# Work moved between the GpSimd and Vector engines in the first projection and the expert splits, with the start-up order rearranged

A Trainium2 kernel in raw Bass, reviewed for correctness before it was run.

## The reference

~~~python
import numpy as np
import jax
import jax.numpy as jnp
def _softmax(x, axis=-1):
    return jax.nn.softmax(x, axis=axis)
def _gelu(x):
    return jax.nn.gelu(x, approximate=True)
def _silu(x):
    return jax.nn.silu(x)
def _sigmoid(x):
    return jax.nn.sigmoid(x)
def _layernorm(x, axis=-1, eps=1e-05):
    m = jnp.mean(x, axis=axis, keepdims=True)
    v = jnp.var(x, axis=axis, keepdims=True)
    return (x - m) / jnp.sqrt(v + eps)
def _scatter_add(tgt, idx, src, axis=0):
    return tgt.at[idx].add(src)
def _segment_sum(src, seg, n):
    return jax.ops.segment_sum(src, seg, n)
kernel_name = 'mk_perceiver_d1_seqx_r2_68bc5c'
def setup_inputs(seed: int=0):
    np.random.seed(seed)
    _w = jnp.asarray
    def _rec_inputs():
        import jax
        import jax.numpy as jnp
        _rk = jax.random.key(seed)
        x = -0.000125 + 0.9999 * jax.random.normal(jax.random.fold_in(_rk, 1), (8, 64, 512), jnp.float32)
        _lenS = 64 - jax.random.randint(jax.random.fold_in(_rk, 7), (8,), 0, max(1, 64 // 4) + 1, jnp.int32)
        _lenS2 = 1601 - jax.random.randint(jax.random.fold_in(_rk, 8), (8,), 0, max(1, 1601 // 4) + 1, jnp.int32)
        _ctx_1024P = jax.random.normal(jax.random.fold_in(_rk, 11), (8, 16, 512), jnp.float32)
        _ctx_1024c = jax.random.dirichlet(jax.random.fold_in(_rk, 511), 0.3 * jnp.ones((16,), jnp.float32), (8, 1601))
        _ctx_1024t = jnp.einsum('bsk,bkd->bsd', _ctx_1024c, _ctx_1024P)
        _ctx_1024t = _ctx_1024t * jax.lax.rsqrt(jnp.mean(jnp.square(_ctx_1024t)) + 1e-12) * 0.953939
        ctx_1024 = -1.52775e-05 + 0.999936 * (_ctx_1024t + 0.3 * jax.random.normal(jax.random.fold_in(_rk, 611), (8, 1601, 512), jnp.float32))
        return (x, ctx_1024)
    x, ctx_1024 = _rec_inputs()
    def _L0_xattn_setup():
        import jax, jax.numpy as jnp
        import numpy as np
        B, LP, LQ, H = (16, 1024, 1024, 512)
        key = jax.random.key(seed)
        k1, k2, k3 = jax.random.split(key, 3)
        proj_p = jax.random.normal(k1, (B, LP, H), dtype=jnp.float32)
        proj_q = jax.random.normal(k2, (B, LQ, H), dtype=jnp.float32)
        W = jax.random.normal(k3, (H, H), dtype=jnp.float32) * (1.0 / np.sqrt(H))
        b = jnp.zeros((H,), dtype=jnp.float32)
        return {'proj_p': proj_p, 'proj_q': proj_q, 'W': W, 'b': b}
    _L0_xattn_all = _L0_xattn_setup()
    _L0_xattn_in = {k: v for k, v in _L0_xattn_all.items() if k in ('W', 'b')}
    del _L0_xattn_all
    def _L0_attn_setup():
        import jax, jax.numpy as jnp
        import numpy as np
        B, S, D, H, DH, FF = (2, 2048, 512, 16, 64, 2048)
        def _ln(x, g, b):
            m = x.mean(-1, keepdims=True)
            v = ((x - m) ** 2).mean(-1, keepdims=True)
            return (x - m) * jax.lax.rsqrt(v + 1e-05) * g + b
        def _phi(x, proj):
            return jax.nn.elu(x @ proj) + 1.0
        key = jax.random.key(seed)
        ks = jax.random.split(key, 10)
        s = 0.02
        return {'x': jax.random.normal(ks[0], (B, S, D), jnp.float32), 'wq': jax.random.normal(ks[1], (D, H * DH), jnp.float32) * s, 'wk': jax.random.normal(ks[2], (D, H * DH), jnp.float32) * s, 'wv': jax.random.normal(ks[3], (D, H * DH), jnp.float32) * s, 'wo': jax.random.normal(ks[4], (H * DH, D), jnp.float32) * s, 'proj': jax.random.normal(ks[5], (DH, DH), jnp.float32) / np.sqrt(DH).astype(np.float32), 'w1': jax.random.normal(ks[6], (D, FF), jnp.float32) * s, 'b1': jnp.zeros((FF,), jnp.float32), 'w2': jax.random.normal(ks[7], (FF, D), jnp.float32) * s, 'b2': jnp.zeros((D,), jnp.float32), 'g1': jnp.ones((D,), jnp.float32), 'beta1': jnp.zeros((D,), jnp.float32), 'g2': jnp.ones((D,), jnp.float32), 'beta2': jnp.zeros((D,), jnp.float32)}
    _L0_attn_all = _L0_attn_setup()
    _L0_attn_in = {k: v for k, v in _L0_attn_all.items() if k in ('wq', 'wk', 'wv', 'wo', 'proj', 'w1', 'b1', 'w2', 'b2', 'g1', 'beta1', 'g2', 'beta2')}
    del _L0_attn_all
    def _L0_ffn_setup():
        import jax, jax.numpy as jnp
        import numpy as np
        B, S, H, F, E, K = (4, 1024, 512, 1024, 8, 2)
        key = jax.random.key(seed)
        k0, k1, k2, k3, k4 = jax.random.split(key, 5)
        return {'hidden_states': jax.random.normal(k0, (B, S, H), dtype=jnp.float32), 'w_router': jax.random.normal(k1, (H, E), dtype=jnp.float32) * 0.02, 'w0': jax.random.normal(k2, (E, H, F), dtype=jnp.float32) * 0.02, 'w1': jax.random.normal(k3, (E, H, F), dtype=jnp.float32) * 0.02, 'wo': jax.random.normal(k4, (E, F, H), dtype=jnp.float32) * 0.02}
    _L0_ffn_all = _L0_ffn_setup()
    _L0_ffn_in = {k: v for k, v in _L0_ffn_all.items() if k in ('w_router', 'w0', 'w1', 'wo')}
    del _L0_ffn_all
    return {'x': x, 'ctx_1024': ctx_1024, 'L0_xattn_W': _L0_xattn_in['W'], 'L0_xattn_b': _L0_xattn_in['b'], 'L0_attn_wq': _L0_attn_in['wq'], 'L0_attn_wk': _L0_attn_in['wk'], 'L0_attn_wv': _L0_attn_in['wv'], 'L0_attn_wo': _L0_attn_in['wo'], 'L0_attn_proj': _L0_attn_in['proj'], 'L0_attn_w1': _L0_attn_in['w1'], 'L0_attn_b1': _L0_attn_in['b1'], 'L0_attn_w2': _L0_attn_in['w2'], 'L0_attn_b2': _L0_attn_in['b2'], 'L0_attn_g1': _L0_attn_in['g1'], 'L0_attn_beta1': _L0_attn_in['beta1'], 'L0_attn_g2': _L0_attn_in['g2'], 'L0_attn_beta2': _L0_attn_in['beta2'], 'L0_ffn_w_router': _L0_ffn_in['w_router'], 'L0_ffn_w0': _L0_ffn_in['w0'], 'L0_ffn_w1': _L0_ffn_in['w1'], 'L0_ffn_wo': _L0_ffn_in['wo']}
def reference(x, ctx_1024, L0_xattn_W, L0_xattn_b, L0_attn_wq, L0_attn_wk, L0_attn_wv, L0_attn_wo, L0_attn_proj, L0_attn_w1, L0_attn_b1, L0_attn_w2, L0_attn_b2, L0_attn_g1, L0_attn_beta1, L0_attn_g2, L0_attn_beta2, L0_ffn_w_router, L0_ffn_w0, L0_ffn_w1, L0_ffn_wo):
    import jax
    import jax.numpy as jnp
    def _L0_xattn_ref(proj_p, proj_q, W, b):
        import jax, jax.numpy as jnp
        import numpy as np
        B, LP, LQ, H = (16, 1024, 1024, 512)
        trans_q = jnp.einsum('bqh,oh->bqo', proj_q, W) + b
        att_weights = jnp.einsum('bph,bqh->bpq', proj_p, trans_q)
        att_norm = jax.nn.softmax(att_weights, axis=-1)
        att_vec = jnp.einsum('bpq,bqh->bph', att_norm, proj_q)
        out = jax.nn.relu(jnp.einsum('bph,oh->bpo', att_vec, W) + b)
        return out
    def _L0_attn_ref(x, wq, wk, wv, wo, proj, w1, b1, w2, b2, g1, beta1, g2, beta2):
        import jax, jax.numpy as jnp
        import numpy as np
        B, S, D, H, DH, FF = (2, 2048, 512, 16, 64, 2048)
        def _ln(x, g, b):
            m = x.mean(-1, keepdims=True)
            v = ((x - m) ** 2).mean(-1, keepdims=True)
            return (x - m) * jax.lax.rsqrt(v + 1e-05) * g + b
        def _phi(x, proj):
            return jax.nn.elu(x @ proj) + 1.0
        b, s, d = x.shape
        h = _ln(x, g1, beta1)
        q = _phi((h @ wq).reshape(b, s, H, DH), proj)
        k = _phi((h @ wk).reshape(b, s, H, DH), proj)
        v = (h @ wv).reshape(b, s, H, DH)
        qs = jnp.moveaxis(q, 1, 0)
        ks_ = jnp.moveaxis(k, 1, 0)
        vs = jnp.moveaxis(v, 1, 0)
        def step(carry, qkv_t):
            kv, ksum = carry
            q_t, k_t, v_t = qkv_t
            kv = kv + k_t[..., :, None] * v_t[..., None, :]
            ksum = ksum + k_t
            num = jnp.einsum('bhd,bhde->bhe', q_t, kv)
            den = jnp.einsum('bhd,bhd->bh', q_t, ksum) + 1e-06
            return ((kv, ksum), num / den[..., None])
        kv0 = jnp.zeros((b, H, DH, DH), x.dtype)
        ks0 = jnp.zeros((b, H, DH), x.dtype)
        _, outs = jax.lax.scan(step, (kv0, ks0), (qs, ks_, vs))
        attn = jnp.moveaxis(outs, 0, 1).reshape(b, s, H * DH) @ wo
        x = x + attn
        h2 = _ln(x, g2, beta2)
        x = x + (jax.nn.gelu(h2 @ w1 + b1, approximate=False) @ w2 + b2)
        return x
    def _L0_ffn_ref(hidden_states, w_router, w0, w1, wo):
        import jax, jax.numpy as jnp
        import numpy as np
        B, S, H, F, E, K = (4, 1024, 512, 1024, 8, 2)
        b, s, h = hidden_states.shape
        e = w_router.shape[1]
        x = hidden_states.reshape(-1, h)
        t = x.shape[0]
        router_logits = x @ w_router
        top_w, top_i = jax.lax.top_k(router_logits, K)
        top_w = jax.nn.softmax(top_w.astype(jnp.float32), axis=-1).astype(x.dtype)
        gating = jnp.zeros((t, e), dtype=x.dtype).at[jnp.arange(t)[:, None], top_i].add(top_w)
        out = jnp.zeros_like(x)
        for ei in range(e):
            hmid = jax.nn.silu(x @ w0[ei]) * (x @ w1[ei])
            out = out + gating[:, ei:ei + 1] * (hmid @ wo[ei])
        return out.reshape(b, s, h)
    x = x + _L0_xattn_ref(_layernorm(x, axis=-1), ctx_1024, L0_xattn_W, L0_xattn_b)
    x = x + _L0_attn_ref(_layernorm(x, axis=-1), L0_attn_wq, L0_attn_wk, L0_attn_wv, L0_attn_wo, L0_attn_proj, L0_attn_w1, L0_attn_b1, L0_attn_w2, L0_attn_b2, L0_attn_g1, L0_attn_beta1, L0_attn_g2, L0_attn_beta2)
    x = x + _L0_ffn_ref(_layernorm(x, axis=-1), L0_ffn_w_router, L0_ffn_w0, L0_ffn_w1, L0_ffn_wo)
    return x
_drawn_inputs = setup_inputs
def setup_inputs(seed=0):
    import zlib
    import numpy as np
    out = dict(_drawn_inputs(seed))
    spreads = {'L0_xattn_b': (0.0, 0.1),
     'L0_attn_b1': (0.0, 0.349),
     'L0_attn_b2': (0.0, 0.1),
     'L0_attn_g1': (1.0, 0.6),
     'L0_attn_beta1': (0.0, 0.685),
     'L0_attn_g2': (1.0, 0.6),
     'L0_attn_beta2': (0.0, 0.771)}
    factors = {'L0_attn_wq': 8.0,
     'L0_attn_wk': 8.0,
     'L0_attn_proj': 8.0,
     'L0_ffn_w_router': 3.094,
     'L0_ffn_w0': 2.766,
     'L0_ffn_w1': 2.708,
     'L0_ffn_wo': 2.71}
    for name, (base, spread) in spreads.items():
        noise = np.random.default_rng([zlib.crc32(name.encode()), seed]).standard_normal(out[name].shape)
        drawn = base * np.exp(spread * noise) if base else spread * noise
        out[name] = jnp.asarray(drawn.astype(out[name].dtype))
    for name, factor in factors.items():
        out[name] = (out[name] * factor).astype(out[name].dtype)
    return out
~~~

## The kernel before

This version passed the check below.

Parts that the change does not touch are left out, as marked.

~~~python
import concourse.bass as bass
from concourse import mybir
from contextlib import ExitStack
def perceiver_block(nc, ins, out):
    f32, f32r = mybir.dt.float32, mybir.dt.float32r
    ACT = mybir.ActivationFunctionType
    ALU = mybir.AluOpType
    AX = mybir.AxisListType
    P = 128
    B, S, D = ins["x"].shape
    KEYS = ins["ctx_1024"].shape[1]
    NT = B * S // P
    KD = D // P
    CH = 4
    FULL = KEYS // P
    NC = FULL // CH + 1
    REM = KEYS - FULL * P
    REMP = REM + REM % 2
    NKT = FULL + 1
    assert FULL % CH == 0 and REM > 0
    EPS = 1e-5
    H, DH = 16, 64
    HD = H * DH
    FF = ins["L0_attn_w1"].shape[1]
    E, _, FE = ins["L0_ffn_w0"].shape
    OV = 7
    NB = E + OV
    RING = 3
    CR = 6
    G = FULL + 1
    NG_ALL = B * G
    AHEAD = 3
# ... lines 33 to 36 left out
    with ExitStack() as ctx:
        def sb(name, shape, dt=f32, scope=ctx):
            return scope.enter_context(nc.sbuf_tensor(name, shape, dt))
        def sem(name):
            return ctx.enter_context(nc.semaphore(name))
        bank = [ctx.enter_context(nc.psum_tensor(f"bank{i}", [P, 512], f32)) for i in range(8)]
# ... lines 43 to 170 left out
        xs = nc.dram_tensor("slots_x", [(NB + 1) * P, D], f32).ap()
        ys = nc.dram_tensor("slots_y", [NB * P, D], f32).ap()
        x_loaded = [sem(f"x_loaded{t}") for t in range(NT)]
        W_loaded = [sem(f"W_loaded{k}") for k in range(KD)]
        b_loaded = sem("b_loaded")
        ctx_loaded = [[sem(f"ctx_loaded{p}_{c}") for c in range(NC)] for p in range(2)]
        pads_zeroed = sem("pads_zeroed")
        const_ready = sem("const_ready")
        dve_step, pool_step = sem("dve_step"), sem("pool_step")
        var_ready, rstd_ready, pn_ready = sem("var_ready"), sem("rstd_ready"), sem("pn_ready")
        pnT_done, pnT_hi_ready, pnT_lo_ready = sem("pnT_done"), sem("pnT_hi_ready"), sem("pnT_lo_ready")
        W_hi_ready, W_lo_ready = sem("W_hi_ready"), sem("W_lo_ready")
        pwT_done, pw_hi_ready, pw_lo_ready = sem("pwT_done"), sem("pw_hi_ready"), sem("pw_lo_ready")
        pb_done, pb_ready = sem("pb_done"), sem("pb_ready")
        t_done, t_hi, t_lo = sem("t_done"), sem("t_hi"), sem("t_lo")
        s_step, s_low, s_ready = sem("s_step"), sem("s_low"), sem("s_ready")
        max_ready, exp_done, rinv_ready = sem("max_ready"), sem("exp_done"), sem("rinv_ready")
        pt_done, pt_hi, pt_lo = sem("pt_done"), sem("pt_hi"), sem("pt_lo")
        nat_hi_ready, nat_lo_ready = sem("nat_hi_ready"), sem("nat_lo_ready")
        v_step, pv_low_ready, av_sum = sem("v_step"), sem("pv_low_ready"), sem("av_sum")
        avt_done = sem("avt_done")
# ... lines 192 to 227 left out
        UNITS = [unit(f"L0_attn_{n}", half) for n in ("wq", "wk", "wv") for half in range(2)]
# ... lines 229 to 231 left out
        NU = len(UNITS)
        USED = [(z_done, 4 * (u + 1)) for u in range(4)] + [(v_done, NT), (v_done, 2 * NT), (ao_done, NT), (ao_done, NT)]
        for i in range(FF // 512):
            USED += [(up_done, 4 * (i + 1)), (dn_done, 4 * (i + 1))]
        def upper(u):
            return w_hi_ready[u % RING], u // RING + 1
        def lower(u):
            return w_lo_ready[u % RING], u // RING + 1
        POOL_WEIGHTS = range(1, 9)
        EU = 6
        POOL_UNITS = (4, 5)
        def expert_unit(e, j):
            w = ins["L0_ffn_" + ("w0", "w1", "w0", "w1", "wo", "wo")[j]]
            w = w[bass.ds(e, 1), :, :].rearrange("o (k p) n -> p (o k) n", p=P)
            return w[:, KD * (j - 4):KD * (j - 3), :] if j >= 4 else w[:, :, 512 * (j // 2):512 * (j // 2 + 1)]
        def turn_of(e, j):
            before = len(range(j, NU, RING)) if j < RING else 0
            return before + e + 1
        def expert_blocks(engine, e):
            most = NB - 1 if isinstance(e, int) else NB - 2
            return [engine.value_load(blocks[0:1, i, bass.ds(e, 1)], min_val=0, max_val=most) for i in range(2)]
        TB = [bank[0], bank[1], bank[2]]
        SB = [bank[3], bank[4]]
        PB = bank[5]
        VB = [bank[6], bank[7]]
        PT_SPLIT = [(0, 8), (8, NKT)]
# ... lines 258 to 269 left out
        def _(sp):
            def load_ctx(b, c):
                src = ins["ctx_1024"][b]
                if c < NC - 1:
                    src = src[0:FULL * P, :].rearrange("(p j) d -> p j d", j=FULL)[:, CH * c:CH * (c + 1), :]
                    dst = raw[b % 2][:, CH * c:CH * (c + 1), :]
                else:
                    src, dst = src[FULL * P:KEYS, :], raw[b % 2][0:REM, FULL, :]
                sp.dma_start(dst, src).then_inc(ctx_loaded[b % 2][c], 16)
            for t in range(NT):
                sp.dma_start(xt[:, t, :], x_v[:, t, :]).then_inc(x_loaded[t], 16)
            load_ctx(0, 0)
            for k in range(KD):
                sp.dma_start(Wn[:, k, :], ins["L0_xattn_W"][k * P:(k + 1) * P, :]).then_inc(W_loaded[k], 16)
            sp.dma_start(b_bc[:, :], ins["L0_xattn_b"].partition_broadcast(P)).then_inc(b_loaded, 16)
            sp.wait_ge(pads_zeroed, 4)
            for b in range(B):
                for c in range(NC):
                    if b >= 2:
                        sp.wait_ge(t_done, G * (b - 2) + chunk_end(c))
                        sp.wait_ge(nat_lo_ready, NKT * (b - 2) + min(CH * (c + 1), NKT))
                    if b > 0 or c > 0:
                        load_ctx(b, c)
            sp.wait_ge(x1_ready, NT)
# ... lines 294 to 313 left out
            def load_expert(e):
                for j in range(EU):
                    if not (isinstance(e, int) and e == 0 and j >= RING):
                        sp.wait_ge(e_lo_ready[j], turn_of(e, j) - 1)
                    sp.dma_start(e_raw[j][:, :, :], expert_unit(e, j)).then_inc(e_loaded[j], 16)
                    if isinstance(e, int) and j == RING - 1:
                        if e == 0:
# ... lines 321 to 332 left out
        def _(pool):
            steps = [0]
            def link(ins_):
                steps[0] += 1
                ins_.then_inc(pool_step, 1)
                pool.wait_ge(pool_step, steps[0])
            link(nc.gpsimd.memset(ident[:, :], 0.0))
            nc.gpsimd.affine_select(out=ident[:, :], in_=ident[:, :], compare_op=ALU.not_equal, fill=1.0, base=0,
                                    pattern=[[-1, P]], channel_multiplier=1).then_inc(const_ready, 1)
            link(nc.gpsimd.memset(mhalf[:, :], -0.5))
            for n in range(2):
                pool.wait_ge(var_ready, n + 1)
                nc.gpsimd.tensor_tensor(rstd[:, 2 * n:2 * n + 2], rstd[:, 2 * n:2 * n + 2], mhalf[:, 2 * n:2 * n + 2],
                                        ALU.pow).then_inc(rstd_ready, 1)
            def lower_values(b, j):
                pool.wait_ge(nat_hi_ready, NKT * b + j + 1)
                nc.gpsimd.tensor_tensor(nat_lo[:, j, :], raw[b % 2][:, j, :], nat_hi[:, j, :].bitcast(f32),
                                        ALU.subtract).then_inc(nat_lo_ready, 1)
            for b in range(B):
                for j in range(NKT):
                    lower_values(b, j)
            def root(count, t):
                pool.wait_ge(var_ready, count)
                nc.gpsimd.tensor_tensor(rstd[:, t:t + 1], rstd[:, t:t + 1], mhalf[:, t:t + 1], ALU.pow).then_inc(rstd_ready, 1)
            for n in range(2):
                for t in range(NT):
                    root(3 + n * NT + t, t)
            pool.wait_ge(x1_ready, NT)
            link(nc.gpsimd.memset(mask[:, :], 1.0))
            link(nc.gpsimd.affine_select(out=mask[:, :], in_=mask[:, :], compare_op=ALU.is_ge, fill=0.0, base=0,
                                         pattern=[[1, P]], channel_multiplier=-1))
            nc.gpsimd.affine_select(out=mask[:, S:P], in_=mask[:, S:P], compare_op=ALU.is_ge, fill=0.0, base=-S,
                                    pattern=[[0, P - S]], channel_multiplier=1).then_inc(mask_ready, 1)
            nc.gpsimd.iota(e_int[:, :], pattern=[[1, E]], base=0, channel_multiplier=0).then_inc(index_ready, 1)
            nc.gpsimd.iota(lane_int[:, :], pattern=[[1, P]], base=0, channel_multiplier=0).then_inc(index_ready, 1)
            link(nc.gpsimd.memset(ones[:, :], 1.0))
            nc.gpsimd.affine_select(out=before[:, :], in_=ones[:, :], compare_op=ALU.is_gt, fill=0.0, base=0,
# ... lines 370 to 372 left out
            for u in POOL_WEIGHTS:
                pool.wait_ge(*upper(u))
                nc.gpsimd.tensor_tensor(w_lo[u % RING][:, :, :], w_raw[u % RING][:, :, :], w_hi[u % RING][:, :, :].bitcast(f32),
                                        ALU.subtract).then_inc(w_lo_ready[u % RING], 1)
            for t in range(NT):
                root(2 * NT + t + 3, t)
            pool.wait_ge(var_ready, 3 * NT + 3)
            nc.gpsimd.tensor_tensor(rstd[:, :], rstd[:, :], mhalf[:, :], ALU.pow).then_inc(rstd_ready, 1)
            def split_w(e, j):
                pool.wait_ge(e_hi_ready[j], turn_of(e, j))
                nc.gpsimd.tensor_tensor(e_lo[j][:, :, :], e_raw[j][:, :, :], e_hi[j][:, :, :].bitcast(f32),
                                        ALU.subtract).then_inc(e_lo_ready[j], 1)
            for j in POOL_UNITS:
                split_w(0, j)
            pool.wait_ge(slots_ready, 2)
            pool.wait_ge(slots_zeroed, 32)
            for k in range(2):
                for t in range(NT):
                    nc.gpsimd.indirect_dma_start(xs[:, :], bass.IndirectOffsetOnAxis(ap=slot_of[k][:, t:t + 1], axis=0),
                                                 xn[:, t, :], None).then_inc(scattered, 16)
            with pool.Fori(1, E) as e:
                for j in POOL_UNITS:
                    split_w(e, j)
            pool.wait_ge(e_lo_ready[3], turn_of(E - 1, 3))
            pool.wait_ge(e_lo_ready[4], turn_of(E - 1, 4))
            pool.wait_ge(prior_stored, 1)
            for t in range(NT):
                for k in range(2):
                    nc.gpsimd.indirect_dma_start(yt[k][:, t, :], None, ys[:, :],
                                                 bass.IndirectOffsetOnAxis(ap=slot_of[k][:, t:t + 1], axis=0)).then_inc(gathered[t], 16)
        @block.scalar
        def _(act):
            def upper_context(n):
# ... lines 406 to 410 left out
                if g < G - 1:
                    nc.scalar.activation(ct_hi[:, n % CR, :], src, ACT.Copy).then_inc(t_hi, 1)
                else:
                    nc.scalar.activation(ct_hi[:, n % CR, 0:KD * REMP].rearrange("p (k n) -> p k n", k=KD),
                                         src.rearrange("p (k n) -> p k n", k=KD)[:, :, 0:REMP], ACT.Copy).then_inc(t_hi, 1)
            def low_scores(b, c):
                act.wait_ge(s_step, G * b + chunk_end(c))
                if NC * b + c >= 2:
                    act.wait_ge(s_ready, NC * b + c - 1)
                nc.scalar.activation(sc_low[c % 2][:, 0:width(c)], SB[c % 2][S:2 * S, 0:width(c)], ACT.Copy).then_inc(s_low, 1)
            def exps(b):
                act.wait_ge(max_ready, b + 1)
# ... lines 423 to 426 left out
            def upper_probs(b, h):
# ... lines 428 to 431 left out
                nc.scalar.activation(pT[:, t0:t1, 0:S], pt_bank(b, h)[:, 0:(t1 - t0) * S].rearrange("p (j s) -> p j s", s=S),
                                     ACT.Copy).then_inc(pt_hi, 1)
            def upper_values(b, j):
                if j % CH == 0:
                    act.wait_ge(ctx_loaded[b % 2][j // CH], 16 * (b // 2 + 1))
                if b >= 1:
                    act.wait_ge(v_step, NKT * (b - 1) + j + 1)
                nc.scalar.activation(nat_hi[:, j, :], raw[b % 2][:, j, :], ACT.Copy).then_inc(nat_hi_ready, 1)
            def low_values(b):
                act.wait_ge(v_step, NKT * (b + 1))
                if b >= 1:
                    act.wait_ge(av_sum, b)
                nc.scalar.activation(pv_low[:, :], VB[b % 2][S:2 * S, :], ACT.Copy).then_inc(pv_low_ready, 1)
            def upper_vectors(q):
                act.wait_ge(avt_done, q + 1)
                if q >= 1:
                    act.wait_ge(xo_done, q)
                nc.scalar.activation(avT_hi[:, :, :], VB[1][:, :].rearrange("p (k n) -> p k n", n=P), ACT.Copy).then_inc(avT_hi_ready, 1)
            def upper_WT(k):
                act.wait_ge(WT_done, k + 1)
                nc.scalar.activation(WT_hi[:, k, :], VB[k % 2][:, :], ACT.Copy).then_inc(WT_hi_ready, 1)
            def upper_pw(m):
                act.wait_ge(pwT_done, m + 1)
                nc.scalar.activation(pw_all[:, m, :, 0:S], bank[3 + m][:, :].rearrange("p (b s) -> p b s", b=B),
                                     ACT.Copy).then_inc(pw_hi_ready, 1)
            for n in range(3):
                upper_context(n)
            for k in range(KD):
                act.wait_ge(W_loaded[k], 16)
                nc.scalar.activation(W_hi[:, k, :], Wn[:, k, :], ACT.Copy).then_inc(W_hi_ready, 1)
                act.wait_ge(pnT_done, k + 1)
                nc.scalar.activation(pnT_hi[:, k, :], bank[3 + k][:, :], ACT.Copy).then_inc(pnT_hi_ready, 1)
            upper_context(3)
            upper_pw(0)
            upper_context(4)
            upper_pw(1)
            upper_context(5)
            upper_pw(2)
            upper_pw(3)
            for s in range(NG_ALL + 18):
                for b in range(B):
# ... lines 473 to 481 left out
                if s == 5:
                    act.wait_ge(pb_done, 1)
                    for half in range(2):
                        nc.scalar.activation(pb[:, :].rearrange("p (t h) -> p t h", h=2)[:, :, half], pb_tile[half * S:(half + 1) * S, :],
                                             ACT.Copy).then_inc(pb_ready, 1)
                for b in range(B):
                    if s == G * b + 14:
# ... lines 489 to 498 left out
            upper_vectors(NT - 1)
            def split_w(u):
                act.wait_ge(w_loaded[u % RING], 16 * (u // RING + 1))
                if u >= RING:
                    act.wait_ge(*USED[u - RING])
                nc.scalar.activation(w_hi[u % RING][:, :, :], w_raw[u % RING][:, :, :], ACT.Copy).then_inc(w_hi_ready[u % RING], 1)
            def upper_xT(n):
                for k in range(KD):
                    act.wait_ge(xT_done, KD * n + k + 1)
                    nc.scalar.activation(xT_hi[:, k, :], bank[k][:, :], ACT.Copy).then_inc(xT_hi_ready, 1)
            split_w(0)
            act.wait_ge(proj_loaded, 32)
            nc.scalar.activation(proj2_hi[:, :], proj2[:, :], ACT.Copy).then_inc(proj_hi_ready, 1)
            upper_xT(0)
            split_w(1)
            split_w(2)
            def upper_z(n):
                act.wait_ge(z_done, n + 1)
                if n >= 2:
                    act.wait_ge(f_done, n - 1)
                nc.scalar.activation(z_hi[n % 2][:, :], bank[n % 2][:, :], ACT.Copy).then_inc(z_hi_ready, 1)
            def exp_neg(n):
                act.wait_ge(neg_ready, n + 1)
# ... lines 522 to 529 left out
            for u in range(2):
                for t in range(NT):
                    n = NT * u + t
                    act.wait_ge(v_done, n + 1)
                    nc.scalar.activation(v1[:, t, 8 * u:8 * (u + 1), 0:DH], bank[4 + n % 2][:, :].rearrange("p (h d) -> p h d", d=DH),
                                         ACT.Copy).then_inc(v_ready, 1)
                split_w(6 + u)
            for t in range(NT):
                for half in range(2):
# ... lines 539 to 541 left out
                    nc.scalar.activation(oT_hi[:, 4 * half:4 * (half + 1), :], bank[4 + half][:, :].rearrange("p (k n) -> p k n", n=P),
                                         ACT.Copy).then_inc(oT_hi_ready, 1)
                if t == 0:
                    split_w(8)
# ... lines 546 to 583 left out
            def expert_block(b, e, again=False, last=False):
# ... lines 585 to 604 left out
                if last:
                    nc.scalar.activation(y_hi[:, :], bank[6][:, :], ACT.Copy).then_inc(y_hi_ready, 1)
                    return
                act.wait_ge(y_stored, 16 * b + 1)
                nc.scalar.activation(yb[:, :], bank[6][:, :], ACT.Copy).then_inc(y_ready, 1)
                split(5)
                act.wait_ge(y_ready, b + 2)
# ... lines 612 to 618 left out
            act.wait_ge(rank_done, 2)
            nc.scalar.activation(in_lastT[:, :, :], bank[5][:, :].rearrange("p (t n) -> p t n", n=P), ACT.Copy).then_inc(gap_exp, 1)
            with act.Fori(0, E - 1) as e:
                first_b, last_b = expert_blocks(act, e)
# ... lines 623 to 632 left out
        def _(dve):
# ... lines 634 to 641 left out
            def lower_context(n):
# ... lines 643 to 645 left out
                if g < G - 1:
                    nc.vector.tensor_tensor(ct_lo[:, n % CR, :], src, ct_hi[:, n % CR, :].bitcast(f32), ALU.subtract).then_inc(t_lo, 1)
                else:
                    nc.vector.tensor_tensor(ct_lo[:, n % CR, 0:KD * REMP].rearrange("p (k n) -> p k n", k=KD),
                                            src.rearrange("p (k n) -> p k n", k=KD)[:, :, 0:REMP],
                                            ct_hi[:, n % CR, 0:KD * REMP].rearrange("p (k n) -> p k n", k=KD).bitcast(f32),
                                            ALU.subtract).then_inc(t_lo, 1)
            def add_scores(b, c):
                dve.wait_ge(s_low, NC * b + c + 1)
# ... lines 655 to 671 left out
            def lower_probs(b, h):
                t0, t1 = PT_SPLIT[h]
                dve.wait_ge(pt_hi, 2 * b + h + 1)
                nc.vector.tensor_tensor(pT[:, t0:t1, S:2 * S], pt_bank(b, h)[:, 0:(t1 - t0) * S].rearrange("p (j s) -> p j s", s=S),
                                        pT[:, t0:t1, 0:S].bitcast(f32), ALU.subtract).then_inc(pt_lo, 1)
            def sum_values(b):
                dve.wait_ge(pv_low_ready, b + 1)
# ... lines 679 to 681 left out
            def lower_vectors(q):
                dve.wait_ge(avT_hi_ready, q + 1)
                nc.vector.tensor_tensor(avT_lo[:, :, :], VB[1][:, :].rearrange("p (k n) -> p k n", n=P), avT_hi[:, :, :].bitcast(f32),
                                        ALU.subtract).then_inc(avT_lo_ready, 1)
            def lower_WT(k):
                dve.wait_ge(WT_hi_ready, k + 1)
                nc.vector.tensor_tensor(WT_lo[:, k, :], VB[k % 2][:, :], WT_hi[:, k, :].bitcast(f32), ALU.subtract).then_inc(WT_lo_ready, 1)
            def lower_pw(m):
                dve.wait_ge(pw_hi_ready, m + 1)
                nc.vector.tensor_tensor(pw_all[:, m, :, S:2 * S], bank[3 + m][:, :].rearrange("p (b s) -> p b s", b=B),
                                        pw_all[:, m, :, 0:S].bitcast(f32), ALU.subtract).then_inc(pw_lo_ready, 1)
            def bias_part(t):
                if t == 0:
                    dve.wait_ge(b_loaded, 16)
                    dve.wait_ge(pnT_done, KD)
                link(nc.vector.tensor_tensor(pn[:, t, :], pn[:, t, :], b_bc[:, :], ALU.mult))
                last = nc.vector.tensor_reduce(pb_tile[:, t:t + 1], pn[:, t, :], AX.X, ALU.add)
                if t == NT - 1:
                    last.then_inc(pb_done, 1)
            for half in range(2):
                for t in (2 * half, 2 * half + 1):
                    dve.wait_ge(x_loaded[t], 16)
                    last = nc.vector.bn_stats(stats[:, t, :], xt[:, t, :])
                link(last)
                for t in (2 * half, 2 * half + 1):
                    last = nc.vector.bn_aggr(mv[:, t, :], stats[:, t, :])
                link(last)
                nc.vector.tensor_scalar(rstd[:, 2 * half:2 * half + 2], mv[:, 2 * half:2 * half + 2, 1], EPS, None, ALU.add).then_inc(var_ready, 1)
            for t in range(NT):
                dve.wait_ge(rstd_ready, t // 2 + 1)
                nc.vector.tensor_scalar(pn[:, t, :], xt[:, t, :], mv[:, t, 0:1], rstd[:, t:t + 1],
                                        ALU.subtract, ALU.mult).then_inc(pn_ready, 1)
            for n in range(3):
                lower_context(n)
            for k in range(KD):
                dve.wait_ge(W_hi_ready, k + 1)
                nc.vector.tensor_tensor(W_lo[:, k, :], Wn[:, k, :], W_hi[:, k, :].bitcast(f32), ALU.subtract).then_inc(W_lo_ready, 1)
                dve.wait_ge(pnT_hi_ready, k + 1)
                nc.vector.tensor_tensor(pnT_lo[:, k, :], bank[3 + k][:, :], pnT_hi[:, k, :].bitcast(f32), ALU.subtract).then_inc(pnT_lo_ready, 1)
            lower_context(3)
            lower_pw(0)
            lower_context(4)
            lower_pw(1)
            lower_context(5)
            lower_pw(2)
            lower_pw(3)
            def residual(t):
                dve.wait_ge(xo_done, t + 1)
                dve.wait_ge(rinv_ready, 2 * t + 2)
                nc.vector.scalar_tensor_tensor(xo[:, :], VB[1][:, :], rinv[:, t:t + 1], b_bc[:, :], ALU.mult, ALU.add).then_inc(xo_taken, 1)
                dve.wait_ge(xo_taken, t + 1)
                nc.vector.scalar_tensor_tensor(xt[:, t, :], xo[:, :], 0.0, xt[:, t, :], ALU.max, ALU.add).then_inc(x1_ready, 1)
# ... lines 734 to 739 left out
            def gained(src, t, count):
                dve.wait_ge(rstd_ready, count)
                link(nc.vector.scalar_tensor_tensor(xn[:, t, :], src[:, t, :], mv[:, t, 0:1], gain[:, :], ALU.subtract, ALU.mult))
                nc.vector.scalar_tensor_tensor(xn[:, t, :], xn[:, t, :], rstd[:, t:t + 1], shift[:, :], ALU.mult, ALU.add).then_inc(xn_ready, 1)
            dve.wait_ge(pads_zeroed, 4)
            for s in range(NG_ALL + 18):
# ... lines 746 to 786 left out
            gained(x1n, NT - 1, 2 * NT + 2)
            def split_w(u):
                dve.wait_ge(*upper(u))
                nc.vector.tensor_tensor(w_lo[u % RING][:, :, :], w_raw[u % RING][:, :, :], w_hi[u % RING][:, :, :].bitcast(f32),
                                        ALU.subtract).then_inc(w_lo_ready[u % RING], 1)
            def lower_xT(n):
                for k in range(KD):
                    dve.wait_ge(xT_hi_ready, KD * n + k + 1)
                    nc.vector.tensor_tensor(xT_lo[:, k, :], bank[k][:, :], xT_hi[:, k, :].bitcast(f32), ALU.subtract).then_inc(xT_lo_ready, 1)
            dve.wait_ge(proj_hi_ready, 1)
            nc.vector.tensor_tensor(proj2_lo[:, :], proj2[:, :], proj2_hi[:, :].bitcast(f32), ALU.subtract).then_inc(proj_lo_ready, 1)
            lower_xT(0)
            split_w(0)
            nc.vector.memset(zeros[:, :], 0.0).then_inc(fixed_ready, 1)
            nc.vector.memset(v1[:, :, :, DH:DH + 1], 1.0).then_inc(fixed_ready, 1)
            def lower_z(n):
                dve.wait_ge(z_hi_ready, n + 1)
                nc.vector.tensor_tensor(z_lo[n % 2][:, :], bank[n % 2][:, :], z_hi[n % 2][:, :].bitcast(f32), ALU.subtract).then_inc(z_lo_ready, 1)
            def negative(n):
                dve.wait_ge(f_done, n + 1)
# ... lines 807 to 820 left out
            NG = 4 * NT
            def masked(n):
# ... lines 823 to 825 left out
                nc.vector.tensor_tensor(at[n % 2][:, :, :], bank[n % 3][:, :].rearrange("p (h q) -> p h q", h=4),
                                        mask[:, :].unsqueeze(1).to_broadcast([P, 4, P]), ALU.mult).then_inc(a_ready, 1)
            def divided(n):
                t, g, s = n // 4, n // 2 % 2, n % 2
# ... lines 830 to 835 left out
                dst = heads[:, t % 2, :].rearrange("p (m s d) -> p m s d", s=2, d=DH)[:, 4 * g:4 * (g + 1), s, :]
                nc.vector.tensor_tensor(dst, o[:, :, 0:DH], den[:, 1, :].unsqueeze(2).to_broadcast([P, 4, DH]), ALU.mult).then_inc(o_ready, 1)
            def lower_oT(t):
                for half in range(2):
                    dve.wait_ge(oT_hi_ready, 2 * t + half + 1)
                    nc.vector.tensor_tensor(oT_lo[:, 4 * half:4 * (half + 1), :], bank[4 + half][:, :].rearrange("p (k n) -> p k n", n=P),
                                            oT_hi[:, 4 * half:4 * (half + 1), :].bitcast(f32), ALU.subtract).then_inc(oT_lo_ready, 1)
            def attended(t):
                dve.wait_ge(ao_done, t + 1)
# ... lines 845 to 869 left out
            for n in range(FF // P):
# ... lines 871 to 874 left out
                dve.wait_ge(gl_hi_ready, n + 1)
                nc.vector.tensor_tensor(gl_lo[n % 2][:, :], gl[n % 2][:, :], gl_hi[n % 2][:, :].bitcast(f32), ALU.subtract).then_inc(gl_lo_ready, 1)
                if n % 4 == 3 and n < FF // P - 1:
                    split_w(11 + 2 * (n // 4))
# ... lines 879 to 884 left out
            for t in range(NT):
                dve.wait_ge(*((last_dn, t + 1) if t < NT - 1 else (dn_done, FF // P)))
                nc.vector.tensor_tensor(xt[:, t, :], xt[:, t, :], bank[4 + t][:, :], ALU.add).then_inc(x2_ready, 1)
            dve.wait_ge(x2_ready, NT)
# ... lines 889 to 900 left out
            link(nc.vector.tensor_scalar(pref[:, :], e_idx[:, :], -1.0, float(E), ALU.mult, ALU.add))
            link(nc.vector.memset(chosen[:, NT, :], 0.0))
            nc.vector.memset(yb[:, 0:256], 0.0).then_inc(y_ready, 1)
            nc.vector.memset(yb[:, 256:512], 0.0).then_inc(y_stored, 1)
            def over_tokens(a):
                return a.unsqueeze(1).to_broadcast([P, NT, E])
            def over_experts(a):
                return a.unsqueeze(2).to_broadcast([P, NT, E])
            def split_e(e, j):
                if j not in POOL_UNITS:
                    dve.wait_ge(e_hi_ready[j], turn_of(e, j))
                    nc.vector.tensor_tensor(e_lo[j][:, :, :], e_raw[j][:, :, :], e_hi[j][:, :, :].bitcast(f32),
                                            ALU.subtract).then_inc(e_lo_ready[j], 1)
            for j in range(RING):
                split_e(0, j)
            dve.wait_ge(logits_done, 1)
            for t in range(NT):
                last = nc.vector.tensor_copy(logits[:, t, :], bank[4 + t][:, 0:E])
            link(last)
            for k in range(2):
                link(nc.vector.reduce_max(best[k][:, :], logits[:, :, :], AX.X))
                link(nc.vector.tensor_tensor(scr[:, :, :], logits[:, :, :], over_experts(best[k][:, :]), ALU.is_equal))
# ... lines 923 to 927 left out
            nc.vector.tensor_tensor(chosen[:, 0:NT, :], pick[0][:, :, :], pick[1][:, :, :], ALU.add).then_inc(chosen_ready, 1)
            nc.vector.tensor_tensor(gap[:, :], best[1][:, :], best[0][:, :], ALU.subtract).then_inc(gap_ready, 1)
            split_e(0, 3)
            dve.wait_ge(rank_done, 1)
# ... lines 932 to 952 left out
            def lower_rows(b):
                dve.wait_ge(xgT_hi_ready, b + 1)
                nc.vector.tensor_tensor(xgT_lo[:, :, :], bank[7][:, :].rearrange("p (k n) -> p k n", n=P), xgT_hi[:, :, :].bitcast(f32),
                                        ALU.subtract).then_inc(xgT_lo_ready, 1)
            def hidden(b, half):
                dve.wait_ge(silu_ready, 2 * b + half + 1)
                dve.wait_ge(unit_done[2 * half + 1], b + 1)
                nc.vector.tensor_tensor(hm[half][:, :], bank[2 * half + 1][:, :], sg[half][:, :], ALU.mult).then_inc(hm_ready, 1)
            def lower_hidden(b, half):
                dve.wait_ge(hmT_hi_ready, 2 * b + half + 1)
                nc.vector.tensor_tensor(hmT_lo[half][:, :, :], bank[4 + half][:, :].rearrange("p (k n) -> p k n", n=P),
                                        hmT_hi[half][:, :, :].bitcast(f32), ALU.subtract).then_inc(hmT_lo_ready, 1)
            def expert_block(b, e, again=False, last=False):
                def split(j):
                    if not again and not last:
                        split_e(e + 1, j)
                hidden(b, 0)
                split(0)
                lower_hidden(b, 0)
                hidden(b, 1)
                if not last:
                    lower_rows(b + 1)
                split(1)
                lower_hidden(b, 1)
                split(2)
                split(3)
            lower_rows(0)
            dve.wait_ge(index_ready, 2)
            nc.vector.tensor_copy(lane[:, :], lane_int[:, :])
            for k in range(2):
                last = nc.vector.scalar_tensor_tensor(rel[k][:, :], upto_extra[:, E - 1:E].to_broadcast([P, NT]), -float(P), slotf[k][:, :],
                                                      ALU.mult, ALU.add)
            link(last)
            nc.vector.scalar_tensor_tensor(gate_part[:, :], rel[0][:, :], 0.0, gate[0][:, :], ALU.is_ge, ALU.mult)
            nc.vector.scalar_tensor_tensor(gate_last[:, :], rel[1][:, :], 0.0, gate[1][:, :], ALU.is_ge, ALU.mult)
            for t in range(NT):
# ... lines 989 to 1010 left out
            def last_added(t):
                dve.wait_ge(last_sum, t + 1)
                nc.vector.scalar_tensor_tensor(xt[:, t, :], bank[t][:, :], gate_last[:, t:t + 1], xt[:, t, :], ALU.mult, ALU.add).then_inc(xo_ready, 1)
            gathered_added(0)
            gathered_added(1)
            dve.wait_ge(y_hi_ready, 1)
            nc.vector.tensor_tensor(y_lo[:, :], bank[6][:, :], y_hi[:, :].bitcast(f32), ALU.subtract).then_inc(y_lo_ready, 1)
            gathered_added(2)
            last_added(0)
# ... lines 1020 to 1024 left out
        def _(pe):
# ... lines 1026 to 1075 left out
            def values(b, j):
# ... lines 1077 to 1086 left out
                nc.tensor.matmul(VB[b % 2][:, :], pT[:, j, :], nat_hi[:, j, :], start=j == 0, stop=False)
                nc.tensor.matmul(VB[b % 2][:, :], pT[:, j, :], nat_lo[:, j, :], start=False, stop=j == NKT - 1).then_inc(v_step, 1)
            def vectors_turned(q):
                pe.wait_ge(av_sum, 2 * q + 2)
# ... lines 1091 to 1097 left out
                    mm.then_inc(xo_done, 1)
            def turned_W(k):
                pe.wait_ge(pw_lo_ready, KD)
                if k >= 2:
                    pe.wait_ge(WT_lo_ready, k - 1)
                for m in range(KD):
                    mm = nc.tensor.transpose(VB[k % 2][:, m * P:(m + 1) * P], Wn[:, m, k * P:(k + 1) * P], ident[:, :])
                mm.then_inc(WT_done, 1)
            pe.wait_ge(const_ready, 1)
            for n in range(3):
                context_turned(n)
            for t in range(NT // 2):
                pe.wait_ge(pn_ready, t + 1)
                for k in range(KD):
                    nc.tensor.transpose(bank[3 + k][:, t * P:(t + 1) * P], pn[:, t, k * P:(k + 1) * P], ident[:, :])
            pe.wait_ge(pn_ready, NT)
            for k in range(KD):
                for t in range(NT // 2, NT):
                    mm = nc.tensor.transpose(bank[3 + k][:, t * P:(t + 1) * P], pn[:, t, k * P:(k + 1) * P], ident[:, :])
                mm.then_inc(pnT_done, 1)
            for m in range(KD):
                if m == 0:
                    pe.wait_ge(pnT_lo_ready, KD)
                for k in range(KD):
                    if m == 0:
                        pe.wait_ge(W_lo_ready, k + 1)
                    mm = product(bank[3 + m][:, :], [(W_hi[:, k, m * P:(m + 1) * P], W_lo[:, k, m * P:(m + 1) * P])],
                                 [(pnT_hi[:, k, :], pnT_lo[:, k, :])], k == 0, k == KD - 1)
                mm.then_inc(pwT_done, 1)
                if m < KD - 1:
                    context_turned(3 + m)
            for s in range(NG_ALL):
                for n in range(turned_upto(s - 1) if s else 6, turned_upto(s)):
                    context_turned(n)
                for b in range(B):
# ... lines 1133 to 1363 left out
def kernel(**inputs):
# ... lines 1365 to 1370 left out
    for name in inputs:
        a = _np.ascontiguousarray(inputs[name])
        arrays[f"in_{name}_dram"] = a
        args[name] = nc.dram_tensor(f"in_{name}_dram", a.shape, _mybir.dt.from_np(a.dtype), kind="ExternalInput").ap()
    out = nc.dram_tensor("out_0_dram", inputs["x"].shape, _mybir.dt.float32, kind="ExternalOutput").ap()
# ... lines 1376 to 1379 left out
~~~

## The change

The change shortens the start of the kernel. Weights load ahead of the first context chunk, and the normalised tokens are turned one token tile per PSUM bank, so splitting can begin once the first tile is turned. GpSimd takes half of the `W_lo` parts and the multiplication of `pn` by the bias. In the expert phase the Vector engine takes over the lower part of unit 4 from expert 1 on, leaving GpSimd only unit 5, and the first half's hidden values are lowered ahead of the weight split.

~~~diff
--- before.py
+++ after.py
@@ -178,9 +178,9 @@
         const_ready = sem("const_ready")
         dve_step, pool_step = sem("dve_step"), sem("pool_step")
         var_ready, rstd_ready, pn_ready = sem("var_ready"), sem("rstd_ready"), sem("pn_ready")
         pnT_done, pnT_hi_ready, pnT_lo_ready = sem("pnT_done"), sem("pnT_hi_ready"), sem("pnT_lo_ready")
-        W_hi_ready, W_lo_ready = sem("W_hi_ready"), sem("W_lo_ready")
+        W_hi_ready, W_lo_ready, W_low_part, pn_scaled = sem("W_hi_ready"), sem("W_lo_ready"), sem("W_low_part"), sem("pn_scaled")
         pwT_done, pw_hi_ready, pw_lo_ready = sem("pwT_done"), sem("pw_hi_ready"), sem("pw_lo_ready")
         pb_done, pb_ready = sem("pb_done"), sem("pb_ready")
         t_done, t_hi, t_lo = sem("t_done"), sem("t_hi"), sem("t_lo")
         s_step, s_low, s_ready = sem("s_step"), sem("s_low"), sem("s_ready")
@@ -238,9 +238,10 @@
         def lower(u):
             return w_lo_ready[u % RING], u // RING + 1
         POOL_WEIGHTS = range(1, 9)
         EU = 6
-        POOL_UNITS = (4, 5)
+        POOL_FIRST = (4, 5)
+        POOL_UNIT = 5
         def expert_unit(e, j):
             w = ins["L0_ffn_" + ("w0", "w1", "w0", "w1", "wo", "wo")[j]]
             w = w[bass.ds(e, 1), :, :].rearrange("o (k p) n -> p (o k) n", p=P)
             return w[:, KD * (j - 4):KD * (j - 3), :] if j >= 4 else w[:, :, 512 * (j // 2):512 * (j // 2 + 1)]
@@ -277,11 +278,11 @@
                     src, dst = src[FULL * P:KEYS, :], raw[b % 2][0:REM, FULL, :]
                 sp.dma_start(dst, src).then_inc(ctx_loaded[b % 2][c], 16)
             for t in range(NT):
                 sp.dma_start(xt[:, t, :], x_v[:, t, :]).then_inc(x_loaded[t], 16)
-            load_ctx(0, 0)
             for k in range(KD):
                 sp.dma_start(Wn[:, k, :], ins["L0_xattn_W"][k * P:(k + 1) * P, :]).then_inc(W_loaded[k], 16)
+            load_ctx(0, 0)
             sp.dma_start(b_bc[:, :], ins["L0_xattn_b"].partition_broadcast(P)).then_inc(b_loaded, 16)
             sp.wait_ge(pads_zeroed, 4)
             for b in range(B):
                 for c in range(NC):
@@ -343,8 +344,15 @@
             for n in range(2):
                 pool.wait_ge(var_ready, n + 1)
                 nc.gpsimd.tensor_tensor(rstd[:, 2 * n:2 * n + 2], rstd[:, 2 * n:2 * n + 2], mhalf[:, 2 * n:2 * n + 2],
                                         ALU.pow).then_inc(rstd_ready, 1)
+            for k in range(KD // 2, KD):
+                pool.wait_ge(W_hi_ready, k + 1)
+                nc.gpsimd.tensor_tensor(W_lo[:, k, :], Wn[:, k, :], W_hi[:, k, :].bitcast(f32), ALU.subtract).then_inc(W_low_part, 1)
+            pool.wait_ge(b_loaded, 16)
+            pool.wait_ge(pnT_done, NT)
+            for t in range(NT):
+                nc.gpsimd.tensor_tensor(pn[:, t, :], pn[:, t, :], b_bc[:, :], ALU.mult).then_inc(pn_scaled, 1)
             def lower_values(b, j):
                 pool.wait_ge(nat_hi_ready, NKT * b + j + 1)
                 nc.gpsimd.tensor_tensor(nat_lo[:, j, :], raw[b % 2][:, j, :], nat_hi[:, j, :].bitcast(f32),
                                         ALU.subtract).then_inc(nat_lo_ready, 1)
@@ -381,19 +389,18 @@
             def split_w(e, j):
                 pool.wait_ge(e_hi_ready[j], turn_of(e, j))
                 nc.gpsimd.tensor_tensor(e_lo[j][:, :, :], e_raw[j][:, :, :], e_hi[j][:, :, :].bitcast(f32),
                                         ALU.subtract).then_inc(e_lo_ready[j], 1)
-            for j in POOL_UNITS:
+            for j in POOL_FIRST:
                 split_w(0, j)
             pool.wait_ge(slots_ready, 2)
             pool.wait_ge(slots_zeroed, 32)
             for k in range(2):
                 for t in range(NT):
                     nc.gpsimd.indirect_dma_start(xs[:, :], bass.IndirectOffsetOnAxis(ap=slot_of[k][:, t:t + 1], axis=0),
                                                  xn[:, t, :], None).then_inc(scattered, 16)
             with pool.Fori(1, E) as e:
-                for j in POOL_UNITS:
-                    split_w(e, j)
+                split_w(e, POOL_UNIT)
             pool.wait_ge(e_lo_ready[3], turn_of(E - 1, 3))
             pool.wait_ge(e_lo_ready[4], turn_of(E - 1, 4))
             pool.wait_ge(prior_stored, 1)
             for t in range(NT):
@@ -453,15 +460,23 @@
             def upper_pw(m):
                 act.wait_ge(pwT_done, m + 1)
                 nc.scalar.activation(pw_all[:, m, :, 0:S], bank[3 + m][:, :].rearrange("p (b s) -> p b s", b=B),
                                      ACT.Copy).then_inc(pw_hi_ready, 1)
+            def upper_W(k):
+                act.wait_ge(W_loaded[k], 16)
+                nc.scalar.activation(W_hi[:, k, :], Wn[:, k, :], ACT.Copy).then_inc(W_hi_ready, 1)
+            def upper_pn(t):
+                act.wait_ge(pnT_done, t + 1)
+                nc.scalar.activation(pnT_hi[:, :, t * P:(t + 1) * P], bank[3 + t][:, :].rearrange("p (k n) -> p k n", n=P),
+                                     ACT.Copy).then_inc(pnT_hi_ready, 1)
+            for k in range(KD - 1):
+                upper_W(k)
+            upper_pn(0)
+            upper_W(KD - 1)
+            for t in range(1, NT):
+                upper_pn(t)
             for n in range(3):
                 upper_context(n)
-            for k in range(KD):
-                act.wait_ge(W_loaded[k], 16)
-                nc.scalar.activation(W_hi[:, k, :], Wn[:, k, :], ACT.Copy).then_inc(W_hi_ready, 1)
-                act.wait_ge(pnT_done, k + 1)
-                nc.scalar.activation(pnT_hi[:, k, :], bank[3 + k][:, :], ACT.Copy).then_inc(pnT_hi_ready, 1)
             upper_context(3)
             upper_pw(0)
             upper_context(4)
             upper_pw(1)
@@ -690,12 +705,9 @@
                 dve.wait_ge(pw_hi_ready, m + 1)
                 nc.vector.tensor_tensor(pw_all[:, m, :, S:2 * S], bank[3 + m][:, :].rearrange("p (b s) -> p b s", b=B),
                                         pw_all[:, m, :, 0:S].bitcast(f32), ALU.subtract).then_inc(pw_lo_ready, 1)
             def bias_part(t):
-                if t == 0:
-                    dve.wait_ge(b_loaded, 16)
-                    dve.wait_ge(pnT_done, KD)
-                link(nc.vector.tensor_tensor(pn[:, t, :], pn[:, t, :], b_bc[:, :], ALU.mult))
+                dve.wait_ge(pn_scaled, t + 1)
                 last = nc.vector.tensor_reduce(pb_tile[:, t:t + 1], pn[:, t, :], AX.X, ALU.add)
                 if t == NT - 1:
                     last.then_inc(pb_done, 1)
             for half in range(2):
@@ -710,15 +722,17 @@
             for t in range(NT):
                 dve.wait_ge(rstd_ready, t // 2 + 1)
                 nc.vector.tensor_scalar(pn[:, t, :], xt[:, t, :], mv[:, t, 0:1], rstd[:, t:t + 1],
                                         ALU.subtract, ALU.mult).then_inc(pn_ready, 1)
+            for k in range(KD // 2):
+                dve.wait_ge(W_hi_ready, k + 1)
+                nc.vector.tensor_tensor(W_lo[:, k, :], Wn[:, k, :], W_hi[:, k, :].bitcast(f32), ALU.subtract).then_inc(W_lo_ready, 1)
+            for t in range(NT):
+                dve.wait_ge(pnT_hi_ready, t + 1)
+                nc.vector.tensor_tensor(pnT_lo[:, :, t * P:(t + 1) * P], bank[3 + t][:, :].rearrange("p (k n) -> p k n", n=P),
+                                        pnT_hi[:, :, t * P:(t + 1) * P].bitcast(f32), ALU.subtract).then_inc(pnT_lo_ready, 1)
             for n in range(3):
                 lower_context(n)
-            for k in range(KD):
-                dve.wait_ge(W_hi_ready, k + 1)
-                nc.vector.tensor_tensor(W_lo[:, k, :], Wn[:, k, :], W_hi[:, k, :].bitcast(f32), ALU.subtract).then_inc(W_lo_ready, 1)
-                dve.wait_ge(pnT_hi_ready, k + 1)
-                nc.vector.tensor_tensor(pnT_lo[:, k, :], bank[3 + k][:, :], pnT_hi[:, k, :].bitcast(f32), ALU.subtract).then_inc(pnT_lo_ready, 1)
             lower_context(3)
             lower_pw(0)
             lower_context(4)
             lower_pw(1)
@@ -906,12 +920,11 @@
                 return a.unsqueeze(1).to_broadcast([P, NT, E])
             def over_experts(a):
                 return a.unsqueeze(2).to_broadcast([P, NT, E])
             def split_e(e, j):
-                if j not in POOL_UNITS:
-                    dve.wait_ge(e_hi_ready[j], turn_of(e, j))
-                    nc.vector.tensor_tensor(e_lo[j][:, :, :], e_raw[j][:, :, :], e_hi[j][:, :, :].bitcast(f32),
-                                            ALU.subtract).then_inc(e_lo_ready[j], 1)
+                dve.wait_ge(e_hi_ready[j], turn_of(e, j))
+                nc.vector.tensor_tensor(e_lo[j][:, :, :], e_raw[j][:, :, :], e_hi[j][:, :, :].bitcast(f32),
+                                        ALU.subtract).then_inc(e_lo_ready[j], 1)
             for j in range(RING):
                 split_e(0, j)
             dve.wait_ge(logits_done, 1)
             for t in range(NT):
@@ -966,17 +979,18 @@
                 def split(j):
                     if not again and not last:
                         split_e(e + 1, j)
                 hidden(b, 0)
+                lower_hidden(b, 0)
                 split(0)
-                lower_hidden(b, 0)
                 hidden(b, 1)
                 if not last:
                     lower_rows(b + 1)
                 split(1)
                 lower_hidden(b, 1)
                 split(2)
                 split(3)
+                split(4)
             lower_rows(0)
             dve.wait_ge(index_ready, 2)
             nc.vector.tensor_copy(lane[:, :], lane_int[:, :])
             for k in range(2):
@@ -1103,25 +1117,21 @@
                 for m in range(KD):
                     mm = nc.tensor.transpose(VB[k % 2][:, m * P:(m + 1) * P], Wn[:, m, k * P:(k + 1) * P], ident[:, :])
                 mm.then_inc(WT_done, 1)
             pe.wait_ge(const_ready, 1)
+            for t in range(NT):
+                pe.wait_ge(pn_ready, t + 1)
+                for k in range(KD):
+                    mm = nc.tensor.transpose(bank[3 + t][:, k * P:(k + 1) * P], pn[:, t, k * P:(k + 1) * P], ident[:, :])
+                mm.then_inc(pnT_done, 1)
             for n in range(3):
                 context_turned(n)
-            for t in range(NT // 2):
-                pe.wait_ge(pn_ready, t + 1)
-                for k in range(KD):
-                    nc.tensor.transpose(bank[3 + k][:, t * P:(t + 1) * P], pn[:, t, k * P:(k + 1) * P], ident[:, :])
-            pe.wait_ge(pn_ready, NT)
-            for k in range(KD):
-                for t in range(NT // 2, NT):
-                    mm = nc.tensor.transpose(bank[3 + k][:, t * P:(t + 1) * P], pn[:, t, k * P:(k + 1) * P], ident[:, :])
-                mm.then_inc(pnT_done, 1)
             for m in range(KD):
                 if m == 0:
-                    pe.wait_ge(pnT_lo_ready, KD)
+                    pe.wait_ge(pnT_lo_ready, NT)
                 for k in range(KD):
                     if m == 0:
-                        pe.wait_ge(W_lo_ready, k + 1)
+                        pe.wait_ge(*((W_lo_ready, k + 1) if k < KD // 2 else (W_low_part, k + 1 - KD // 2)))
                     mm = product(bank[3 + m][:, :], [(W_hi[:, k, m * P:(m + 1) * P], W_lo[:, k, m * P:(m + 1) * P])],
                                  [(pnT_hi[:, k, :], pnT_lo[:, k, :])], k == 0, k == KD - 1)
                 mm.then_inc(pwT_done, 1)
                 if m < KD - 1:
~~~

## The check

The check is the build for the chip, then a run in the instruction-level simulator with its race detector on. The run must end, and the outputs must be finite and agree with the reference within bounds. The ways it can end:

A. it passes
B. a data race: two accesses to the same memory (SBUF, PSUM or DRAM) that nothing orders, a PSUM bank conflict among them
C. a semaphore race: a wait that different increments can meet, or an increment or clear that is not ordered with a wait and can change what the wait sees
D. deadlock or hang: instructions wait on each other for ever, whether the build finds the cycle, the simulator stops, or the run times out
E. NaN or inf turns up in an output or on the way
F. wrong values: finite, but they differ from the reference by more than the check allows
G. a read of memory that was never written or still holds another tile's data, or an access out of bounds
H. the build refuses the kernel: no space, an operand or instruction that the hardware rules do not allow, or a check of the builder such as low-precision accumulation
I. the chip stops the program with an error

## The review, before the run

Sizes: NT = KD = 4, FULL = 12, NKT = 13, E = 8, EU = 6, RING = 3.

**Token transposes, banks 3 to 6.**
- PE writes `bank[3 + t][:, k * P:(k + 1) * P]` after `pn_ready` t+1. ACT reads that bank after `pnT_done` t+1, and DVE reads it after `pnT_hi_ready` t+1. No two engines hold one bank at once.
- The products overwrite banks 3 to 6 only after `pe.wait_ge(pnT_lo_ready, NT)`, when both readers are done.
- Layout: the bank holds (k, token), viewed as `p (k n) -> p k n` and stored to `pnT_hi[:, :, t*P:(t+1)*P]`. `pnT_hi[:, k, :]` is still all 512 tokens of chunk k.

**`W_lo` in two halves.**
- DVE writes k = 0, 1 and GpSimd writes k = 2, 3, which are disjoint. Both wait on `W_hi_ready` k+1, and only ACT raises it, in order of k.
- PE waits `W_lo_ready` 1, 2 and then `W_low_part` 1, 2. Each total is exactly 2.
- `W_lo_ready` now ends at 2 instead of 4. No shown line waits for more.

**`pn` scaled on GpSimd.**
- The in-place write follows `pool.wait_ge(pnT_done, NT)`, so every transpose has read `pn`. The DVE write of `pn` precedes those transposes through `pn_ready`.
- DVE reduces tile t after `pn_scaled` t+1.
- DVE no longer waits on `b_loaded`, yet `residual` reads `b_bc`. GpSimd waits on `b_loaded` before raising `pn_scaled`, so the order holds transitively.
- `pb_done` sits on the fourth reduce of an in-order engine, as before.

**Start-up cycles.**
- ACT runs W0, W1, W2, pn0, W3, pn1 to pn3, then the contexts.
- PE turns `pn` before the contexts and needs only `const_ready` and `pn_ready`.
- GpSimd has raised both early `rstd_ready` counts before its new waits, so DVE can finish `pn`.
- SP issues x, W, the context chunk and the bias before its first wait. No cycle exists.

**Unit 4 handover.**
- `e_lo_ready[4]` gets 1 increment from GpSimd (expert 0) and 7 from DVE (experts 1 to 7). That makes 8 = `turn_of(7, 4)`, which GpSimd's wait on `e_lo_ready[4]` before the gathers needs.
- The two sources are ordered. GpSimd's first increment meets SP's wait of 1, then come the load of expert 1, the ACT upper part and `e_hi_ready[4]` = 2. Only then does DVE increment. `w_lo_ready` already mixes the two engines.
- The new load of `e_raw[4]` waits for the previous lower part. Reuse of `e_hi[4]` and `e_lo[4]` rests on the same ACT gating that GpSimd relied on.
- GpSimd still does `split_w(e, 5)` for e = 1 to 7, plus units 4 and 5 of expert 0. Nothing is split twice or missed.

**Order inside `expert_block` on DVE.**
- `lower_hidden(b, 0)` now precedes `split(0)`. It needs ACT's copy of the turned `hm[0]`, which follows `hidden(b, 0)`. `split(0)` makes weights for the next expert, and `lower_hidden(b, 0)` does not need them. The `again` and `last` blocks already ran without a split there.
- `split(4)` comes last, after DVE has supplied everything for block b and `lower_rows(b + 1)`. ACT and PE can therefore finish unit 4.
- SP's wait on `e_lo_ready[4]` is no later in the DVE order than the existing kind of wait on unit 3, apart from one more split.

**Types.** The GpSimd operands are all in SBUF, and float32 minus a bitcast upper part is already used there. The arithmetic is the same as on DVE. Two more semaphores are a small cost.

**Least trusted place:** the unit 4 handover, because ACT's and PE's halves of `expert_block` are not shown. A leftover use of `POOL_UNITS` or a wait for `W_lo_ready` = 4 in unseen lines would also break it, but nothing shown suggests either.

A 0.89, B 0.03, C 0.02, D 0.03, E 0.00, F 0.01, G 0.01, H 0.01, I 0.00

Forecast: A

## The result

The version passed the check. It also gave the right result on a Trainium2 chip.

## Which parts matter

Each of these was run through the same check:

- the change without its part at lines 457 to 697 (from `for n in range(3):`) of the kernel before: failed with a data race ("RaceCondition: Single-core race (core 0) / READ(pnT_hi) without proper synchronization with prior op WRITE(pnT_hi) which is Activation instruction #7, but this READ is only synchronized with Activation instructions through #6. / Prior Instruction I-621 : ACT Activation wait:S[pnT_done]>=2 out=[dt.float32r@pnT_hi_set+512:[[2048, 128], [1, 512]]] in=[dt.float32@bank4_set:[[512, 128], [1, 512]], 0, 1, 0] func=ActivationFunctionType.Copy  update:S[pnT_hi_ready]++1")
- the change without its part at lines 970 to 1123 (from `split(0)`) of the kernel before: deadlocked ("DeadlockException: Deadlock detected! / simulate(): machine quiescent with 66 timeline(s) still parked — deadlock: /   core 0 I-1938: parked on SemWait { wait: SyncWait { sync_type: semaphore, id: 137, ant_name: Some("t_hi"), wait_mode: sem_ge_imm, wait_value: Some(4), wait_reg: None }, receive_overhead_ns: 7 }")

## Why

**Turned tokens.** PE fills `bank[3 + t]` with one token tile. ACT reads that bank after `act.wait_ge(pnT_done, t + 1)`, and DVE after `dve.wait_ge(pnT_hi_ready, t + 1)`. Writer and both readers now count token tiles, and DVE reads exactly the columns that ACT's t-th copy wrote.

The first left-out run keeps the old ACT loop and the old `bias_part`. Counted from 1, ACT's order there is contexts 0 to 2 (#1 to #3), W 0 (#4), pn 0 (#5), W 1 (#6), pn 1 (#7). DVE has waited for `W_hi_ready` 2, which is #6, and `pnT_hi_ready` 1, which is #5.

DVE then reads `pnT_hi[:, :, 0:P]`, which spans all four chunks. Chunk 1 starts at element 512, where the race report places the write by #7. The count was met, but it meant a chunk and not a token tile.

**`W_lo` halves.** DVE raises `W_lo_ready` twice and GpSimd raises `W_low_part` twice. PE takes the matching one: `(W_lo_ready, k + 1) if k < KD // 2 else (W_low_part, k + 1 - KD // 2)`.

The second left-out run restores the old PE start and the old DVE expert order. In code order:
- DVE raises `W_lo_ready` for k = 0 and 1, lowers the four token tiles and contexts 0 to 2, then reaches `lower_context(3)`.
- PE turns contexts 0 to 2 and the tokens, and in the m = 0 product reaches `pe.wait_ge(W_lo_ready, k + 1)` for k = 2, which asks for 3. `context_turned(3)` stands after that product.
- ACT reaches `upper_context(3)` after the first three contexts.

PE waits for a third increment that no shown line gives, so the fourth context is never turned. ACT then cannot copy it, and the waiter on `t_hi` 4 stays parked. The wait fits DVE's `lower_context(3)`, but its line is left out. The message names one of 66 parked timelines, so PE's place in the chain is read from code. By the code, the old bank layout also fed the new ACT copies the wrong columns; the run stopped before any output could show it.

**Scaling `pn` in place.** `pool.wait_ge(pnT_done, NT)` puts the multiplication after the last transpose, and `dve.wait_ge(pn_scaled, t + 1)` puts each reduction after its product. A smaller `pnT_done` count would let GpSimd overwrite `pn` under PE (not run). `b_bc` reaches DVE through GpSimd's `b_loaded` wait and then `pn_scaled`.

**Unit 4.** GpSimd lowers expert 0, and DVE lowers experts 1 to 7 through the new `split(4)`. That gives 8 increments, which is `turn_of(7, 4)`. Without `split(4)`, `e_lo_ready[4]` would stop at 1, and GpSimd's wait before the gathers could not be met (not run). The second left-out run removes `split(4)` too, but stopped at the fourth context, so it says nothing about this.

**Order in `expert_block`.** `split(0)` prepares the next expert's weights, so `lower_hidden(b, 0)` may go first. No run isolates this move.

The full version passed, so the left-out ACT and PE expert lines agree with the handover. The evidence does not show how they do it, nor whether the change is faster.

## On a chip

The version gave the right result on a Trainium2 chip, so correctness is not left open for that run. Speed is: the SBUF page of the Trainium skill says a Vector instruction with two SBUF inputs contends with a GpSimd instruction that reads SBUF, so the two halves of `W_lo` may overlap less than the split suggests. No timing is shown.

## The review in hindsight

The forecast was right. Two steps carried it. The review matched each half of `W_lo` to its own semaphore, noting that `W_lo_ready` "now ends at 2 instead of 4"; the second left-out run fits exactly that shortfall. It also tied the token banks to one count on PE, ACT and DVE, and the first left-out run shows the race that appears when ACT's count keeps its old meaning.

One line carries little weight. "SP's wait on `e_lo_ready[4]` is no later in the DVE order than the existing kind of wait on unit 3, apart from one more split" holds as qualified, since `split(4)` comes one split after `split(3)`, but it does not by itself rule out a cycle. The sounder ground is the line before it: by then DVE has given block b, and block b + 1's rows, all they need from it.

The least trusted place was the unit 4 handover. Neither left-out run tested it, because both failed in the start-up section.

## What to carry to other kernels

When a loop is regrouped, for example from chunks to token tiles, check that every engine's count on the shared semaphore now stands for the same piece. A wait can be met on time and still cover the wrong bytes, as the first left-out run shows.
When one engine's work is split between two, add up the increments each semaphore still receives and compare them with every wait on it. A waiter left at a total that no longer arrives hangs, and the report may name a wait further down the chain.
